# A change to a kernel

A Trainium2 kernel in raw Bass. Each change is traced through the code before it is run; then its result is given, and at the end why.

## The inputs

From the reference program:

~~~python
kernel_name = 'mk_conv_seq_d4_conv_nchw512_r2_d8dd5d'
~~~

The reference program's inputs, by name, type and shape:

~~~text
x: float32 [16, 256, 32, 32]
L0_conv_Wq: float32 [128, 256]
L0_conv_bq: float32 [128]
L0_conv_Wk: float32 [128, 256]
L0_conv_bk: float32 [128]
L0_conv_Wv: float32 [128, 256]
L0_conv_bv: float32 [128]
L0_conv_Wr: float32 [256, 128]
L0_conv_br: float32 [256]
L0_conv_gamma: float32 [256]
L0_conv_beta: float32 [256]
L0_conv_running_mean: float32 [256]
L0_conv_running_var: float32 [256]
L1_conv_gn_scale: float32 [256]
L1_conv_gn_bias: float32 [256]
L1_conv_w_qkv: float32 [768, 256]
L1_conv_b_qkv: float32 [768]
L1_conv_w_proj: float32 [256, 256]
L1_conv_b_proj: float32 [256]
L2_conv_norm1_w: float32 [256]
L2_conv_norm1_b: float32 [256]
L2_conv_kv_w: float32 [512, 256]
L2_conv_kv_b: float32 [512]
L2_conv_norm2_w: float32 [256]
L2_conv_norm2_b: float32 [256]
L2_conv_out_w: float32 [256, 256]
L2_conv_out_b: float32 [256]
L3_conv_bias: float32 [256]
L3_conv_up_filter: float32 [12]
L3_conv_down_filter: float32 [12]
~~~

## The kernel

This version passes the check below. Parts that the changes do not touch are left out, as marked.

~~~python
from contextlib import ExitStack
import concourse.bass as bass
from concourse import mybir
ALU = mybir.AluOpType
ACT = mybir.ActivationFunctionType
AX_X = mybir.AxisListType.X
F32 = mybir.dt.float32
F32R = mybir.dt.float32r
B, C, H, W = 16, 256, 32, 32
P = 128
CT = C // P
N = H * W
HALF = N // 2
NT = N // P
CR = C // 2
Q4 = 4
HEADS, DH = 8, 32
GROUPS4 = HEADS // Q4
UNITS = GROUPS4 * 2
STACK = 3 * DH
EPS = 1e-5
UPH = 2 * H
UPT = UPH // 2
TAPS = 12
REACH = 3
WIN = 2 * REACH + 1
ROOT2 = float(2.0 ** 0.5)
SLOPE = 0.2
VEC = {}
# ... lines 30 to 33 left out
NVEC = sum(n for _, n in VEC.values())
LEAD = 2
STEPS = UNITS * NT
SIDE = {
# ... lines 38 to 48 left out
OF_B, OF_J = ("q1", "k1", "v1"), ("l0", "corr", "soft", "av", "wr", "stats1", "norm1", "q0", "k0", "v0")
FIRST = [name for names in SIDE.values() for name in names if name.startswith(OF_J)]
def beside(n, i, j):
    for name in SIDE.get(n, ()):
        if name == "copy_x" or name.startswith(OF_B) or (i is not None and not name.startswith(OF_J)) \
                or (j is not None and name.startswith(OF_J)):
            yield name
START = 1
class Signal:
    def __init__(self, sem, per_image, size=1):
        self.sem, self.per_image, self.size = sem, per_image, size
    def __call__(self, image, k):
        image, away = image if isinstance(image, tuple) else (image, 0)
        return image * (self.per_image * self.size) + ((away * self.per_image + k) * self.size + START)
def number(image):
    return image[0] + image[1] if isinstance(image, tuple) else image
def chain_kernel(nc, x, weights, vectors, rows, filters, consts, out):
    with ExitStack() as ctx:
        def sb(name, shape, dt=F32, over=None):
            return (over or ctx).enter_context(nc.sbuf_tensor(name, shape, dt))
        looped = []
        def signal(name, per_image, size=1):
            made = Signal(ctx.enter_context(nc.semaphore(name)), per_image, size)
            if per_image:
                looped.append(made)
            return made
        ps = ctx.enter_context(nc.psum_tensor("ps", [P, 8, HALF], F32))
# ... lines 76 to 105 left out
        pick = sb("pick", [8 * Q4, 4, P])
        spare = sb("spare", [P, 1])
        xn1 = sb("xn1", [P, CT, N])
        ks = sb("ks", [P, HEADS, N], F32R)
        qs = sb("qs", [P, UNITS, Q4, HALF], F32R)
        vo = sb("vo", [P, NT, HEADS, DH])
        stat = sb("stat", [P, 2, 4 * Q4])
        rsum = sb("rsum", [P, 4 * Q4])
        mrow = sb("mrow", [4 * Q4, P], F32R)
        srow = sb("srow", [8 * Q4, 2, P])
        prob = sb("prob", [P, 2, Q4, HALF])
        recs = sb("recs", [P, HALF])
        att1 = sb("att1", [P, GROUPS4, N])
# ... lines 119 to 152 left out
        def v(name, i=0):
            at = VEC[name][0]
            return vec[:, at + i:at + i + 1]
        def vv(name):
            at, n = VEC[name]
            return vec[:, at:at + n]
        def both(at=6):
            return ps[:, at:at + 2, :].rearrange("p a n -> p (a n)")
        def gn_ps(n):
            return ps[:, 7 if n == 2 else 6, 0:2 * CT].rearrange("p (c s) -> p c s", s=2)
        consts_in = signal("consts_in", 0)
        prep_v = signal("prep_v", 0)
        prep_p = signal("prep_p", 0)
# ... lines 166 to 189 left out
        stack_ok = [signal(f"stack_ok{g}", 6 * Q4, 16) for g in range(GROUPS4)]
        v1_mm = signal("v1_mm", 2)
        v1_ok = signal("v1_ok", 4)
        max_mm = signal("max_mm", STEPS * 2)
        max_ok = signal("max_ok", STEPS * 2)
        sum_ok = signal("sum_ok", STEPS * 2)
        rec_ok = signal("rec_ok", UNITS)
        row_mm = signal("row_mm", UNITS)
        row_ok = signal("row_ok", UNITS * 2)
        row_in = signal("row_in", UNITS, 16)
# ... lines 200 to 202 left out
        spread_mm = signal("spread_mm", UNITS)
        spread_ok = signal("spread_ok", UNITS)
# ... lines 205 to 241 left out
                 (pick, consts["pick"]),
                 (up_h, filters["up_h"]), (up_w, filters["up_w"]), (dn_h, filters["dn_h"]), (dn_w, filters["dn_w"])]
        PREP_V = 27
        PREP_P = 4
        def periods(eng, first, period, last):
            first()
            period(0, None, 1)
            with eng.Fori(1, B - 1) as b:
                period((b, 0), (b, -1), (b, 1))
            period(B - 1, B - 2, None)
            last(B - 1)
        def copied(eng, n, *images):
            if n % 4 or not isinstance(images[0], tuple):
                return images
            register = eng.alloc_register(f"image_at_step{n}")
            eng.reg_mov(register, images[0][0])
            copy = eng.snap(register, min_val=1, max_val=B - 2)
            return [(copy, away) for _, away in images]
        def row_step(n, j):
            if n % NT != NT - 1 - LEAD:
                return None
            u = n // NT + 1
            return u if u < UNITS else (0 if j is not None else None)
        block = ctx.enter_context(nc.Block())
        @block.sync
        def _(sp):
            for made in looped:
                sp.sem_inc(made.sem, START)
            for dst, src in loads:
                sp.dma_start(dst[:, 0:WIN] if dst is dn_h else dst[tuple(slice(None) for _ in dst.shape)], src).then_inc(consts_in.sem, 16)
            def load(j):
                for ct in range(CT):
                    sp.dma_start(xb[:, ct, :], x[number(j), ct * P:(ct + 1) * P, :]).then_inc(x_in.sem, 16)
            def copy_x(b, i, j):
                if i is not None:
                    sp.wait_ge(xn2_ok.sem, xn2_ok(i, 2))
                sp.dma_start(xa[:, :, :], xb[:, :, :]).then_inc(xa_in.sem, 16)
                if j is not None:
                    sp.wait_ge(xa_in.sem, xa_in(b, 1))
                    load(j)
            def stack(b, before, g, part):
                sp.wait_ge(hi1_ok.sem, hi1_ok(b, 2 * g + part + 1))
                sp.wait_ge(lo1_ok.sem, lo1_ok(b, 2 * g + part + 1))
                if before is not None:
                    sp.wait_ge(s_mm.sem, s_mm(before, STEPS * Q4 // 2 * (g + 1)))
                for h in range(Q4):
                    for r, of in enumerate(((hi1, lo1, hi1), (hi1, hi1, lo1))[part]):
# ... lines 289 to 296 left out
                              .then_inc(stack_ok[g].sem, 16)
            def rows_in(b, u):
                sp.wait_ge(row_ok.sem, row_ok(b, 2 * u + 1))
                sp.dma_start(qs[STACK:STACK + 1, u, :, :].bitcast(F32), mrow[:, :].bitcast(F32))\
                    .then_inc(row_in.sem, 16)
            def store(i, ct):
                sp.wait_ge(o3_ok.sem, o3_ok(i, ct + 1))
                sp.dma_start(out[number(i), ct * P:(ct + 1) * P, :], o3[:, ct, :]).then_inc(stored.sem, 16)
            def side(name, b, i, j):
                if name == "copy_x":
                    copy_x(b, i, j)
                elif name in ("q1", "k1"):
                    stack(b, i, 1, int(name == "k1"))
                elif name in ("q0", "k0"):
                    stack(j, b, 0, int(name == "k0"))
                elif name in ("dn03", "dn13"):
                    store(i, int(name[2]))
            def first():
                load(0)
                for name in FIRST:
                    side(name, None, None, 0)
                rows_in(0, 0)
            def period(b, i, j):
                for n in range(STEPS):
                    b, i, j = copied(sp, n, b, i, j)
                    if n and row_step(n - 1, j) is not None:
                        u = row_step(n - 1, j)
                        rows_in(b if u else j, u)
                    for name in [*beside(2 * n, i, j), *beside(2 * n + 1, i, j)]:
                        side(name, b, i, j)
            def last(i):
                for names in SIDE.values():
                    for name in names:
                        if not name.startswith(OF_B + OF_J) and name != "copy_x":
                            side(name, None, i, None)
            periods(sp, first, period, last)
            sp.wait_ge(stored.sem, stored(B, 0))
        @block.gpsimd
        def _(pool):
            pool.memset(minus_half[:, :], -0.5).then_inc(prep_p.sem, 1)
            pool.wait_ge(prep_p.sem, 1)
            pool.memset(ks[STACK:STACK + 1, :, :].bitcast(F32), 1.0).then_inc(prep_p.sem, 1)
            pool.wait_ge(prep_p.sem, 2)
            pool.wait_ge(consts_in.sem, 16 * len(loads))
            pool.tensor_scalar(inv0[:, :], vv("var"), EPS, None, ALU.add).then_inc(prep_p.sem, 1)
            pool.wait_ge(prep_p.sem, 3)
            pool.tensor_tensor(inv0[:, :], inv0[:, :], minus_half[:, :], ALU.pow).then_inc(prep_p.sem, 1)
            def side(name, b, i, j):
                if name in ("norm1a", "norm2a", "norm3a"):
                    n = int(name[4]) - 1
                    pool.wait_ge(gn_v[n].sem, gn_v[n](j if n == 0 else i, 9))
                    pool.tensor_tensor(rstd[:, n, :], gve[:, n, :], minus_half[:, :], ALU.pow).then_inc(gn_p[n].sem, 1)
            def first():
                for name in FIRST:
                    side(name, None, None, 0)
            def period(b, i, j):
                for n in range(STEPS):
                    b, i, j = copied(pool, n, b, i, j)
                    for name in [*beside(2 * n, i, j), *beside(2 * n + 1, i, j)]:
                        side(name, b, i, j)
            def last(i):
                for names in SIDE.values():
                    for name in names:
                        if not name.startswith(OF_B + OF_J):
                            side(name, None, i, None)
            periods(pool, first, period, last)
        @block.vector
        def _(dve):
            dve.wait_ge(consts_in.sem, 16 * len(loads))
            dve.wait_ge(prep_p.sem, PREP_P)
            done = 0
            def prepared(ins):
                nonlocal done
                done += 1
                ins.then_inc(prep_v.sem, 1)
# ... lines 372 to 389 left out
            def stepper(n, i, k):
                def step(ins):
                    nonlocal k
                    k += 1
                    ins.then_inc(gn_v[n].sem, 1)
                def last():
                    dve.wait_ge(gn_v[n].sem, gn_v[n](i, k))
                return step, last
# ... lines 398 to 431 left out
            def apply_norm(n, dst, src, ok):
                for ct in range(CT):
                    dve.tensor_scalar(dst[:, ct, :], src[:, ct, :], ga[:, n, ct:ct + 1], gb[:, n, ct:ct + 1],
                                      ALU.mult, ALU.add).then_inc(ok.sem, 1)
            def turn(j, m):
                dst, pattern = ((qT0, "p (h w) -> p h w"), (kT0, "p (h w) -> p h w"), (vT0, "p (h w) -> p w h"))[m]
                dve.wait_ge(l0_sb.sem, l0_sb(j, m + 1))
                dve.transpose(dst[:, :, :], slots0[:, m % 2, :].rearrange(pattern, h=H)).then_inc(tr0.sem, 1)
# ... lines 440 to 447 left out
            def weights0(j):
                dve.wait_ge(exp0.sem, exp0(j, 1))
                dve.transpose(pT0, e0).then_inc(pT0_ok.sem, 1)
                dve.tensor_reduce(sum0[:, :], e0, AX_X, ALU.add).then_inc(sum0_ok.sem, 1)
                dve.wait_ge(sum0_ok.sem, sum0_ok(j, 1))
                dve.reciprocal(sum0[:, :], sum0[:, :]).then_inc(sum0_ok.sem, 1)
            def result0(j):
                dve.wait_ge(sum0_ok.sem, sum0_ok(j, 2))
                dve.wait_ge(av0.sem, av0(j, 1))
                dve.tensor_tensor(y0, ps[:, 6:8, :].rearrange("p a (c n) -> p (a c) n", n=32),
                                  sum0[:, :].unsqueeze(2).to_broadcast([P, 32, 32]), ALU.mult).then_inc(y0_ok.sem, 1)
                dve.wait_ge(y0_ok.sem, y0_ok(j, 1))
                dve.transpose(yc0[:, :, :].rearrange("p h w -> p w h"),
                              y0.rearrange("p c w -> p w c")).then_inc(yc0_ok.sem, 1)
            def residual0(j, ct):
                dve.wait_ge(wr_mm.sem, wr_mm(j, ct + 1))
                dve.scalar_tensor_tensor(out=xb[:, ct, :], in0=both(), scalar=inv0[:, ct:ct + 1], in1=xb[:, ct, :],
                                         op0=ALU.mult, op1=ALU.add).then_inc(res0.sem, 1)
                dve.wait_ge(res0.sem, res0(j, ct + 1))
                dve.tensor_scalar(xb[:, ct, :], xb[:, ct, :], add0[:, ct:ct + 1], None, ALU.add).then_inc(x1_ok.sem, 1)
            def low(b, g, part):
                k = 2 * g + part
                dve.wait_ge(hi1_ok.sem, hi1_ok(b, k + 1))
                dve.scalar_tensor_tensor(out=lo1[:, part, :], in0=both(), scalar=v("b_qk", k),
                                         in1=hi1[:, part, :].bitcast(F32), op0=ALU.add, op1=ALU.subtract)\
                    .then_inc(lo1_ok.sem, 1)
            def values_in(b, g):
                dve.wait_ge(v1_mm.sem, v1_mm(b, g + 1))
                for m in range(2):
                    dve.tensor_tensor(vo[:, 4 * m:4 * m + 4, g * Q4:(g + 1) * Q4, 0:DH],
                                      ps[:, 6 + m, :].rearrange("p (s h d) -> p s h d", s=4, d=DH),
                                      rowc[:, g * P:(g + 1) * P].rearrange("p (s h d) -> p s h d", s=1, d=DH)
                                      .to_broadcast([P, 4, Q4, DH]), ALU.add).then_inc(v1_ok.sem, 1)
            def max_steps(b, m, pair):
                k = 4 * (2 * (m % 2) + pair) + m % NT // 2
                dve.wait_ge(max_mm.sem, max_mm(b, 2 * m + pair + 1))
                dve.tensor_reduce(stat[:, 0, k:k + 1], both(2), AX_X, ALU.max, negate=True).then_inc(max_ok.sem, 1)
            def sums_in(b, u):
                dve.wait_ge(sum_ok.sem, sum_ok(b, 2 * NT * (u + 1)))
                dve.reciprocal(stat[:, 1, :], rsum[:, :]).then_inc(rec_ok.sem, 1)
            def rows_turned(b, u):
                dve.wait_ge(row_mm.sem, row_mm(b, u + 1))
                dve.wait_ge(row_in.sem, row_in(b, u))
                dve.tensor_copy(mrow[:, :], ps[0:4 * Q4, 2, 0:P]).then_inc(row_ok.sem, 1)
                dve.wait_ge(spread_mm.sem, spread_mm(b, u - 1))
                dve.tensor_copy(srow[:, u % 2, :], ps[0:8 * Q4, 2, 0:P]).then_inc(row_ok.sem, 1)
            def reciprocals_in(b, u):
                dve.wait_ge(spread_mm.sem, spread_mm(b, u + 1))
                dve.wait_ge(att_ok.sem, att_ok(b, u))
                dve.tensor_copy(recs[:, :], ps[:, 5, :]).then_inc(spread_ok.sem, 1)
            def normalise(b, u):
                g, th = u // 2, u % 2
                dve.wait_ge(av_mm.sem, av_mm(b, (u + 1) * NT))
                dve.wait_ge(spread_ok.sem, spread_ok(b, u + 1))
                dve.tensor_tensor(att1[:, g, th * HALF:(th + 1) * HALF], ps[:, 4, :], recs[:, :],
                                  ALU.mult).then_inc(att_ok.sem, 1)
            def residual1(i, ct):
                dve.wait_ge(proj_mm.sem, proj_mm(i, ct + 1))
                dve.wait_ge(xa_in.sem, xa_in(i, 1))
                dve.scalar_tensor_tensor(out=xa[:, ct, :], in0=both(), scalar=v("b_proj", ct), in1=xa[:, ct, :],
                                         op0=ALU.add, op1=ALU.add).then_inc(x2_ok.sem, 1)
            def kv_in(i, m):
                if m == 0:
                    dve.memset(v2[:, :, C:C + 1], 1.0).then_inc(ones2.sem, 1)
                for t in (2 * m, 2 * m + 1):
                    dve.wait_ge(kv_mm.sem, kv_mm(i, t + 1))
                    dve.tensor_tensor(k2[:, t, :], ps[:, 6 + t % 2, 0:C], rowc[:, C:2 * C], ALU.add).then_inc(kv_ok.sem, 1)
                    dve.tensor_tensor(v2[:, t, 0:C], ps[:, 6 + t % 2, C:2 * C], rowc[:, 2 * C:3 * C],
                                      ALU.add).then_inc(kv_ok.sem, 1)
            def k_maxima(i, b, m):
                if m == 0:
# ... lines 519 to 523 left out
            def q_maxima(m):
                at = slice(4 * m, 4 * m + 4)
                dve.tensor_reduce(rmx[:, at], k2[:, at, :], AX_X, ALU.max, negate=True).then_inc(rmx_ok.sem, 1)
            def k_maxima_joined(i):
                dve.wait_ge(cmt_mm.sem, cmt_mm(i, 1))
                dve.tensor_reduce(cmc[:, :], ps[:, 6, 0:C].rearrange("p (a n) -> p a n", a=CT), AX_X, ALU.max)\
                    .then_inc(cmc_ok.sem, 1)
            def spread_in(i):
                dve.wait_ge(cmb_mm.sem, cmb_mm(i, 1))
                dve.tensor_copy(cmx[:, :], ps[:, 7, 0:C]).then_inc(cmb_ok.sem, 1)
            def k_less_max(i, m):
                at = slice(4 * m, 4 * m + 4)
                dve.wait_ge(cmb_ok.sem, cmb_ok(i, 1))
                dve.wait_ge(qe_ok.sem, qe_ok(i, 4 * m + 4))
                dve.tensor_tensor(k2[:, at, :], k2[:, at, :], cmx[:, :].unsqueeze(1).to_broadcast([P, 4, C]),
                                  ALU.subtract).then_inc(ksub.sem, 1)
# ... lines 540 to 546 left out
            def context_in(i, ct):
                dve.wait_ge(ctx_mm.sem, ctx_mm(i, ct + 1))
                dve.reciprocal(crec[:, ct:ct + 1], ps[:, 6 + ct, C:C + 1]).then_inc(crec_ok.sem, 1)
                dve.wait_ge(crec_ok.sem, crec_ok(i, ct + 1))
                dve.tensor_scalar(ctx2[:, ct, :], ps[:, 6 + ct, 0:C], crec[:, ct:ct + 1], None,
                                  ALU.mult).then_inc(ctx_ok.sem, 1)
            def q_turned(i, m):
                for hf in range(2):
                    dve.wait_ge(qt_mm.sem, qt_mm(i, 2 * m + hf + 1))
                    dve.tensor_copy(qc[:, m, hf * HALF:(hf + 1) * HALF], ps[:, 6 + hf, :]).then_inc(qc_ok.sem, 1)
            def z_in(i, m):
                dve.wait_ge(z_mm.sem, z_mm(i, m + 1))
                dve.tensor_tensor(z3[:, 2 * m:2 * m + 2, :], ps[:, 6 + m % 2, :].rearrange("p (s c) -> p s c", s=2),
                                  b_z[:, :].unsqueeze(1).to_broadcast([P, 2, C]), ALU.add).then_inc(z_ok.sem, 1)
            def leaky(i, f):
                dve.wait_ge(relu_ok.sem, relu_ok(i, f + 1))
                tile = up3[:, 4 * (f % 8):4 * (f % 8) + 4, :].rearrange("p s c -> p (s c)")
                dve.scalar_tensor_tensor(out=tile, in0=ps[:, 6 + f % 2, :], scalar=SLOPE * ROOT2, in1=tile,
                                         op0=ALU.mult, op1=ALU.add).then_inc(up_ok.sem, 1)
# ... lines 566 to 639 left out
            def first():
                for name in FIRST:
                    side(name, None, None, 0)
                for m in range(NT):
                    max_steps(0, m, 0)
                    max_steps(0, m, 1)
                sums_in(0, 0)
                rows_turned(0, 0)
                for m in range(NT, NT + LEAD):
                    max_steps(0, m, 0)
                    max_steps(0, m, 1)
            def period(b, i, j):
                for n in range(STEPS):
                    b, i, j = copied(dve, n, b, i, j)
                    if n and row_step(n - 1, j) is not None:
                        u = row_step(n - 1, j)
                        sums_in(b if u else j, u)
                        rows_turned(b if u else j, u)
                    for pair in range(2):
                        m = n + NT + LEAD
                        if m < STEPS:
                            max_steps(b, m, pair)
                        elif j is not None:
                            max_steps(j, m - STEPS, pair)
                        of, u = (b, n // NT - 1) if n else (i, UNITS - 1)
                        if n % NT == 0 and of is not None:
                            if pair == 0:
                                reciprocals_in(of, u)
                            else:
                                normalise(of, u)
                        for name in beside(2 * n + pair, i, j):
                            side(name, b, i, j)
            def last(i):
                reciprocals_in(i, UNITS - 1)
                normalise(i, UNITS - 1)
                for names in SIDE.values():
                    for name in names:
                        if not name.startswith(OF_B + OF_J):
                            side(name, None, i, None)
            periods(dve, first, period, last)
        @block.scalar
        def _(act):
            act.wait_ge(consts_in.sem, 16 * len(loads))
            act.wait_ge(prep_v.sem, PREP_V + 1)
            def exponentials(b, i, n, pair):
                for h in (2 * pair, 2 * pair + 1):
                    k = Q4 * n + h
                    if h == 0:
                        if n > 0:
                            act.wait_ge(av_mm.sem, av_mm(b, n - 1))
                        elif i is not None:
                            act.wait_ge(av_mm.sem, av_mm(i, STEPS - 1))
                    act.wait_ge(s_mm.sem, s_mm(b, k + 1))
                    act.activation(prob[:, n % 2, h, :], ps[:, k % 2, :], ACT.Exp).then_inc(p_ok.sem, 1)
            def sums(b, m, pair):
                k = 4 * (2 * (m % 2) + pair) + m % NT // 2
                act.wait_ge(max_ok.sem, max_ok(b, 2 * m + pair + 1))
                act.activation(both(2), both(2), ACT.Exp, bias=stat[:, 0, k:k + 1], accum_out=rsum[:, k:k + 1])\
                    .then_inc(sum_ok.sem, 1)
            def qkv0(j, b, m):
                act.wait_ge(l0_mm.sem, l0_mm(j, m + 1))
                if m == 0 and b is not None:
                    act.wait_ge(stack_ok[1].sem, stack_ok[1](b, 6 * Q4))
                if m == 2:
                    act.wait_ge(tr0.sem, tr0(j, 1))
                act.activation(slots0[:, m % 2, :], both(), ACT.Identity, bias=v(("bq", "bk", "bv")[m]))\
                    .then_inc(l0_sb.sem, 1)
            def high(b, g, part):
                k = 2 * g + part
                act.wait_ge(qk1_mm.sem, qk1_mm(b, k + 1))
                if g == 1:
                    act.wait_ge(stack_ok[0].sem, stack_ok[0](b, 6 * Q4))
                act.activation(hi1[:, part, :], both(), ACT.Identity, bias=v("b_qk", k)).then_inc(hi1_ok.sem, 1)
            def side(name, b, i, j):
                digit = int(name[-1]) if name[-1].isdigit() else None
                if name in ("l0q", "l0k", "l0v"):
                    qkv0(j, b, "qkv".index(name[2]))
                elif name == "soft1":
                    act.wait_ge(sub0.sem, sub0(j, 1))
                    act.activation(e0, e0, ACT.Exp).then_inc(exp0.sem, 1)
                elif name in ("q0", "k0"):
                    high(j, 0, int(name == "k0"))
                elif name in ("q1", "k1"):
                    high(b, 1, int(name == "k1"))
                elif name in ("qe0", "qe1"):
                    act.wait_ge(rmx_ok.sem, rmx_ok(i, digit + 1))
                    for t in range(4 * digit, 4 * digit + 4):
                        act.activation(qe[:, t, :], k2[:, t, :], ACT.Exp, bias=rmx[:, t:t + 1],
                                       accum_out=qsum[:, t:t + 1]).then_inc(qe_ok.sem, 1)
                elif name in ("kexp0", "kexp1"):
                    at = slice(4 * digit, 4 * digit + 4)
                    act.wait_ge(ksub.sem, ksub(i, digit + 1))
                    act.activation(k2[:, at, :], k2[:, at, :], ACT.Exp).then_inc(ke_ok.sem, 1)
                elif name in ("o20", "o21"):
                    act.wait_ge(o2_mm.sem, o2_mm(i, digit + 1))
                    act.activation(o2[:, digit, :], both(), ACT.Copy).then_inc(o2_ok.sem, 1)
                elif name == "norm3b":
                    act.wait_ge(gn_v[2].sem, gn_v[2](i, 12))
                    for ct in range(CT):
                        act.activation(o2[:, ct, :], o2[:, ct, :], ACT.Gelu, bias=gb[:, 2, ct:ct + 1],
                                       scale=ga[:, 2, ct:ct + 1]).then_inc(g2_ok.sem, 1)
                elif name.startswith("up"):
                    for f in (2 * digit, 2 * digit + 1):
                        act.wait_ge(up_mm.sem, up_mm(i, f + 1))
                        act.activation(up3[:, 4 * (f % 8):4 * (f % 8) + 4, :].rearrange("p s c -> p (s c)"),
                                       ps[:, 6 + f % 2, :], ACT.Relu, scale=(1.0 - SLOPE) * ROOT2)\
                            .then_inc(relu_ok.sem, 1)
                elif name in ("dn03", "dn13"):
                    ct = int(name[2])
                    act.wait_ge(dn_mm.sem, dn_mm(i, ct + 1))
                    act.activation(o3[:, ct, :], both(), ACT.Copy).then_inc(o3_ok.sem, 1)
            def first():
                for name in FIRST:
                    side(name, None, None, 0)
                for m in range(NT + LEAD):
                    sums(0, m, 0)
                    sums(0, m, 1)
            def period(b, i, j):
                for n in range(STEPS):
                    b, i, j = copied(act, n, b, i, j)
                    for pair in range(2):
                        exponentials(b, i, n, pair)
                        m = n + NT + LEAD
                        if m < STEPS:
                            sums(b, m, pair)
                        elif j is not None:
                            sums(j, m - STEPS, pair)
                        for name in beside(2 * n + pair, i, j):
                            side(name, b, i, j)
            def last(i):
                for names in SIDE.values():
                    for name in names:
                        if not name.startswith(OF_B + OF_J):
                            side(name, None, i, None)
            periods(act, first, period, last)
        @block.tensor
        def _(pe):
            pe.wait_ge(consts_in.sem, 16 * len(loads))
            pe.wait_ge(prep_p.sem, PREP_P)
            pe.wait_ge(prep_v.sem, PREP_V + 1)
            def product(dst, pairs):
                for n, (lhsT, rhs) in enumerate(pairs):
                    ins = pe.matmul(dst, lhsT, rhs, start=(n == 0), stop=(n == len(pairs) - 1))
                return ins
            def both_halves(weights, src, signal):
                for hf in range(2):
                    ins = product(ps[:, 6 + hf, :], [(w, s[:, hf * HALF:(hf + 1) * HALF]) for w, s in zip(weights, src)])
                ins.then_inc(signal.sem, 1)
            def channel_tiles(t):
                return [t[:, ct, :] for ct in range(CT)]
            def average(n, i, matrix):
                pe.wait_ge(gn_v[n].sem, gn_v[n](i, 5))
                pe.matmul(gn_ps(n), matrix[:, :], mv[:, n, :, :], start=True, stop=True).then_inc(gn_mm[n].sem, 1)
            def logits(b, n, pair, i):
                u, s = n // NT, n % NT
                for h in (2 * pair, 2 * pair + 1):
                    k = Q4 * n + h
                    if k >= 2:
                        pe.wait_ge(p_ok.sem, p_ok(b, k - 1))
                    elif i is not None:
                        pe.wait_ge(p_ok.sem, p_ok(i, STEPS * Q4 + k - 1))
                    if s == 0 and h == 0:
                        pe.wait_ge(row_in.sem, row_in(b, u + 1))
                    pe.matmul(ps[:, k % 2, :], ks[0:STACK + 1, (u // 2) * Q4 + h, s * P:(s + 1) * P],
                              qs[0:STACK + 1, u, h, :], start=True, stop=True).then_inc(s_mm.sem, 1)
            def max_products(b, m, pair, i=None):
                u, s = m // NT, m % NT
                if m in (0, STEPS // 2) and pair == 0:
                    pe.wait_ge(stack_ok[u // 2].sem, stack_ok[u // 2](b, 6 * Q4))
                if m or pair:
                    pe.wait_ge(sum_ok.sem, sum_ok(b, 2 * m + pair))
                elif i is not None:
                    pe.wait_ge(sum_ok.sem, sum_ok(i, 2 * STEPS))
                head = 2 * (s % 2) + pair
                for e in range(2):
                    ins = pe.matmul(ps[:, 2 + e, :], qs[0:STACK, u, head, (s // 2) * P:(s // 2 + 1) * P],
                                    ks[0:STACK, (u // 2) * Q4 + head, e * HALF:(e + 1) * HALF],
                                    start=True, stop=True)
                ins.then_inc(max_mm.sem, 1)
            def rows(b, u):
                pe.wait_ge(rec_ok.sem, rec_ok(b, u + 1))
                pe.transpose(ps[0:8 * Q4, 2, 0:P], stat[:, :, :].rearrange("p a k -> p (a k)"), ident[:, :])\
                  .then_inc(row_mm.sem, 1)
            def rows_gone(b, u):
                pe.wait_ge(row_ok.sem, row_ok(b, 2 * u + 2))
            def values(b, n, i=None):
                u, s = n // NT, n % NT
                pe.wait_ge(p_ok.sem, p_ok(b, Q4 * n + Q4))
                if s == 0 and n > 0:
                    pe.wait_ge(att_ok.sem, att_ok(b, u))
                elif n == 0 and i is not None:
                    pe.wait_ge(att_ok.sem, att_ok(i, UNITS))
                for h in range(Q4):
                    ins = pe.matmul(ps[DH * h:DH * h + DH, 4, :], vo[:, s, (u // 2) * Q4 + h, :],
                                    prob[:, n % 2, h, :], start=(s == 0), stop=(s == NT - 1))
                ins.then_inc(av_mm.sem, 1)
            def spread(b, u):
                pe.wait_ge(spread_ok.sem, spread_ok(b, u))
                for t in range(4):
                    ins = pe.matmul(ps[:, 5, t * P:(t + 1) * P], pick[:, t, :], srow[:, u % 2, :], start=True, stop=True)
                ins.then_inc(spread_mm.sem, 1)
            def qkv0(b, i, j, m):
                if m == 0:
                    pe.wait_ge(x_in.sem, x_in(j, 2))
                    if i is not None:
                        pe.wait_ge(cmb_ok.sem, cmb_ok(i, 1))
                    elif b is not None:
                        pe.wait_ge(v1_ok.sem, v1_ok(b, 4))
                else:
                    pe.wait_ge(l0_sb.sem, l0_sb(j, m))
                both_halves([wq0[:, kt, m * CR:(m + 1) * CR] for kt in range(CT)], channel_tiles(xb), l0_mm)
            def one_column(bank):
                pe.matmul(ps[:, bank, 0:1], ident[:, :], ident[:, 0:1], start=True, stop=True)
            def scores0(j, q):
# ... lines 854 to 925 left out
            def maxima_turned(i):
                pe.wait_ge(cmx_ok.sem, cmx_ok(i, CT))
                for ct in range(CT):
                    ins = pe.transpose(ps[:, 6, ct * P:(ct + 1) * P], cmx[:, ct * P:(ct + 1) * P], ident[:, :])
                ins.then_inc(cmt_mm.sem, 1)
            def maxima_spread(i):
                pe.wait_ge(cmc_ok.sem, cmc_ok(i, 1))
                for ct in range(CT):
                    ins = pe.matmul(ps[:, 7, ct * P:(ct + 1) * P], cmc[:, ct:ct + 1].to_broadcast([P, P]),
                                    ident[:, :], start=True, stop=True)
                ins.then_inc(cmb_mm.sem, 1)
# ... lines 937 to 1012 left out
            def side(name, b, i, j):
                digit = int(name[-1]) if name[-1].isdigit() else None
                if name in ("l0q", "l0k", "l0v"):
                    qkv0(b, i, j, "qkv".index(name[2]))
                elif name.startswith("corr"):
                    scores0(j, digit)
                elif name.startswith("av"):
                    values0(i, j, digit)
                elif name in ("wr0", "wr1"):
                    wr(i, j, digit)
                elif name == "norm1a":
                    if i is not None:
                        pe.wait_ge(o2_ok.sem, o2_ok(i, 2))
                    average(0, j, avg8)
                elif name in ("q0", "k0"):
                    qk1(j, i, 0, int(name == "k0"))
                elif name in ("q1", "k1"):
                    qk1(b, i, 1, int(name == "k1"))
                elif name == "v0":
                    v1(j, i, 0)
                elif name == "v1":
                    v1(b, i, 1)
                elif name in ("proj0", "proj1"):
                    proj(b, i, digit)
                elif name == "norm2a":
                    if b is not None:
                        pe.wait_ge(v1_ok.sem, v1_ok(b, 4))
                    average(1, i, avg16)
                elif name == "norm3a":
                    if j is not None:
                        pe.wait_ge(lo1_ok.sem, lo1_ok(j, 1))
                    average(2, i, avg16)
                elif name.startswith("kv"):
                    kv(i, digit)
                elif name == "kmaxT":
                    maxima_turned(i)
                elif name == "spread":
                    maxima_spread(i)
                elif name in ("context0", "context1"):
                    context(i, j, digit)
                elif name in ("qT0", "qT1"):
                    q_turned(i, j, digit)
                elif name in ("o20", "o21"):
                    o2_product(i, j, digit)
                elif name.startswith("z"):
                    z_product(i, j, digit)
                elif name.startswith("up"):
                    for f in (2 * digit, 2 * digit + 1):
                        up(i, f)
                elif name.startswith("dn"):
                    down(i, int(name[2]), digit)
            def first():
                for name in FIRST:
                    side(name, None, None, 0)
                for m in range(NT):
                    max_products(0, m, 0)
                    max_products(0, m, 1)
                rows(0, 0)
                rows_gone(0, 0)
                for m in range(NT, NT + LEAD):
                    max_products(0, m, 0)
                    max_products(0, m, 1)
            def period(b, i, j):
                for n in range(STEPS):
                    b, i, j = copied(pe, n, b, i, j)
                    for pair in range(2):
                        logits(b, n, pair, i)
                        if pair == 0 and n and row_step(n - 1, j) is not None:
                            u = row_step(n - 1, j)
                            rows(b if u else j, u)
                            rows_gone(b if u else j, u)
                        m = n + NT + LEAD
                        if m < STEPS:
                            max_products(b, m, pair)
                        elif j is not None:
                            max_products(j, m - STEPS, pair, b)
                        if pair == 0 and (n or i is not None):
                            of, before = (b, n - 1) if n else (i, STEPS - 1)
                            if n % NT == 0:
                                spread(of, before // NT)
                            values(of, before, i)
                        for name in beside(2 * n + pair, i, j):
                            side(name, b, i, j)
            def last(i):
                spread(i, UNITS - 1)
                values(i, STEPS - 1)
                for names in SIDE.values():
                    for name in names:
                        if not name.startswith(OF_B + OF_J):
                            side(name, None, i, None)
            periods(pe, first, period, last)
def kernel(x, **w):
# ... lines 1105 to 1107 left out
    def tiles(a):
        a = np.asarray(a)
        return np.ascontiguousarray(a.reshape(-1, P, a.shape[-1]).transpose(1, 0, 2))
    def toeplitz(taps, index):
        padded = np.concatenate([np.asarray(taps)[::-1], np.zeros(1, np.float32)])
        return padded[np.where((index >= 0) & (index < TAPS), index, TAPS)]
# ... lines 1114 to 1154 left out
    ap = {k: nc.dram_tensor("in_" + k, t.shape, mybir.dt.from_np(t.dtype), kind="ExternalInput").ap()
          for k, t in arrays.items()}
    out = nc.dram_tensor("out", (B, C, N), F32, kind="ExternalOutput").ap()
# ... lines 1158 to 1161 left out
~~~

## The check

Each version is built for the chip and then run in the instruction-level simulator with its race detector on. The run must end, and the outputs must be finite and agree with the reference within bounds. A version can fail by a data race, a semaphore race, a deadlock, NaN or inf, wrong values, a read of memory that it has not written, or a refusal by the build. The simulator fills memory that was never written with NaN and refuses most reads of bytes that still belong to an earlier tile.

## Change 1, to the kernel above

~~~diff
--- before.py
+++ after.py
@@ -109,10 +109,13 @@
         ks = sb("ks", [P, HEADS, N], F32R)
         qs = sb("qs", [P, UNITS, Q4, HALF], F32R)
         vo = sb("vo", [P, NT, HEADS, DH])
+        mxh = sb("mxh", [P, 4 * Q4, 2])
+        sumh = sb("sumh", [P, 2, 4 * Q4, 2])
+        apart = sb("apart", [P, 4 * Q4, 2])
+        rsum = sb("rsum", [P, 4 * Q4])
         stat = sb("stat", [P, 2, 4 * Q4])
-        rsum = sb("rsum", [P, 4 * Q4])
         mrow = sb("mrow", [4 * Q4, P], F32R)
-        srow = sb("srow", [8 * Q4, 2, P])
+        srow = sb("srow", [8 * Q4, P])
         prob = sb("prob", [P, 2, Q4, HALF])
         recs = sb("recs", [P, HALF])
         att1 = sb("att1", [P, GROUPS4, N])
@@ -190,10 +193,12 @@
         stack_ok = [signal(f"stack_ok{g}", 6 * Q4, 16) for g in range(GROUPS4)]
         v1_mm = signal("v1_mm", 2)
         v1_ok = signal("v1_ok", 4)
-        max_mm = signal("max_mm", STEPS * 2)
-        max_ok = signal("max_ok", STEPS * 2)
-        sum_ok = signal("sum_ok", STEPS * 2)
-        rec_ok = signal("rec_ok", UNITS)
+        max_mm = signal("max_mm", STEPS * Q4)
+        max_ok = signal("max_ok", STEPS * Q4)
+        sum_ok = signal("sum_ok", STEPS * Q4)
+        join_v = signal("join_v", UNITS * 2)
+        apart_ok = signal("apart_ok", UNITS)
+        rec_ok = signal("rec_ok", UNITS * 3)
         row_mm = signal("row_mm", UNITS)
         row_ok = signal("row_ok", UNITS * 2)
         row_in = signal("row_in", UNITS, 16)
@@ -242,7 +247,8 @@
                  (pick, consts["pick"]),
                  (up_h, filters["up_h"]), (up_w, filters["up_w"]), (dn_h, filters["dn_h"]), (dn_w, filters["dn_w"])]
         PREP_V = 27
-        PREP_P = 4
+        PREP_P = 5
+        MAX_BANKS = (2, 3, 5)
         def periods(eng, first, period, last):
             first()
             period(0, None, 1)
@@ -257,11 +263,10 @@
             eng.reg_mov(register, images[0][0])
             copy = eng.snap(register, min_val=1, max_val=B - 2)
             return [(copy, away) for _, away in images]
-        def row_step(n, j):
-            if n % NT != NT - 1 - LEAD:
-                return None
-            u = n // NT + 1
-            return u if u < UNITS else (0 if j is not None else None)
+        def spread_bank(t):
+            return MAX_BANKS[(Q4 * NT * ((t + 1) % UNITS) + 2) % 3]
+        def turn_at(n):
+            return (n - 1) // NT + 1 if n % NT == NT - LEAD else None
         block = ctx.enter_context(nc.Block())
         @block.sync
         def _(sp):
@@ -297,7 +302,7 @@
                               .then_inc(stack_ok[g].sem, 16)
             def rows_in(b, u):
                 sp.wait_ge(row_ok.sem, row_ok(b, 2 * u + 1))
-                sp.dma_start(qs[STACK:STACK + 1, u, :, :].bitcast(F32), mrow[:, :].bitcast(F32))\
+                sp.dma_start(qs[STACK:STACK + 1, u % UNITS, :, :].bitcast(F32), mrow[:, :].bitcast(F32))\
                     .then_inc(row_in.sem, 16)
             def store(i, ct):
                 sp.wait_ge(o3_ok.sem, o3_ok(i, ct + 1))
@@ -319,9 +324,9 @@
             def period(b, i, j):
                 for n in range(STEPS):
                     b, i, j = copied(sp, n, b, i, j)
-                    if n and row_step(n - 1, j) is not None:
-                        u = row_step(n - 1, j)
-                        rows_in(b if u else j, u)
+                    t = turn_at(n)
+                    if t is not None and (t < UNITS or j is not None):
+                        rows_in(b, t)
                     for name in [*beside(2 * n, i, j), *beside(2 * n + 1, i, j)]:
                         side(name, b, i, j)
             def last(i):
@@ -337,9 +342,11 @@
             pool.wait_ge(prep_p.sem, 1)
             pool.memset(ks[STACK:STACK + 1, :, :].bitcast(F32), 1.0).then_inc(prep_p.sem, 1)
             pool.wait_ge(prep_p.sem, 2)
+            pool.memset(stat[:, :, :], 1.0).then_inc(prep_p.sem, 1)
+            pool.wait_ge(prep_p.sem, 3)
             pool.wait_ge(consts_in.sem, 16 * len(loads))
             pool.tensor_scalar(inv0[:, :], vv("var"), EPS, None, ALU.add).then_inc(prep_p.sem, 1)
-            pool.wait_ge(prep_p.sem, 3)
+            pool.wait_ge(prep_p.sem, 4)
             pool.tensor_tensor(inv0[:, :], inv0[:, :], minus_half[:, :], ALU.pow).then_inc(prep_p.sem, 1)
             def side(name, b, i, j):
                 if name in ("norm1a", "norm2a", "norm3a"):
@@ -480,21 +487,35 @@
                                       .to_broadcast([P, 4, Q4, DH]), ALU.add).then_inc(v1_ok.sem, 1)
             def max_steps(b, m, pair):
                 k = 4 * (2 * (m % 2) + pair) + m % NT // 2
-                dve.wait_ge(max_mm.sem, max_mm(b, 2 * m + pair + 1))
-                dve.tensor_reduce(stat[:, 0, k:k + 1], both(2), AX_X, ALU.max, negate=True).then_inc(max_ok.sem, 1)
-            def sums_in(b, u):
-                dve.wait_ge(sum_ok.sem, sum_ok(b, 2 * NT * (u + 1)))
+                for e in range(2):
+                    at = Q4 * m + 2 * pair + e
+                    dve.wait_ge(max_mm.sem, max_mm(b, at + 1))
+                    dve.tensor_reduce(mxh[:, k, e:e + 1], ps[:, MAX_BANKS[at % 3], :], AX_X, ALU.max,
+                                      negate=True).then_inc(max_ok.sem, 1)
+            def maxima_joined(b, t):
+                dve.wait_ge(max_ok.sem, max_ok(b, Q4 * NT * (t + 1)))
+                dve.wait_ge(row_mm.sem, row_mm(b, t))
+                dve.tensor_tensor(stat[:, 0, :].bitcast(F32R), mxh[:, :, 0], mxh[:, :, 1], ALU.min).then_inc(join_v.sem, 1)
+                dve.wait_ge(join_v.sem, join_v(b, 2 * t + 1))
+                dve.tensor_tensor(apart[:, :, :], stat[:, 0, :].unsqueeze(2).to_broadcast([P, 4 * Q4, 2]), mxh[:, :, :],
+                                  ALU.subtract).then_inc(join_v.sem, 1)
+            def sums_joined(b, t):
+                dve.wait_ge(row_mm.sem, row_mm(b, t + 1))
+                dve.wait_ge(apart_ok.sem, apart_ok(b, t + 1))
+                dve.tensor_tensor(apart[:, :, :], apart[:, :, :], sumh[:, t % 2, :, :], ALU.mult).then_inc(rec_ok.sem, 1)
+                dve.wait_ge(rec_ok.sem, rec_ok(b, 3 * t + 1))
+                dve.tensor_tensor(rsum[:, :], apart[:, :, 0], apart[:, :, 1], ALU.add).then_inc(rec_ok.sem, 1)
+                dve.wait_ge(rec_ok.sem, rec_ok(b, 3 * t + 2))
                 dve.reciprocal(stat[:, 1, :], rsum[:, :]).then_inc(rec_ok.sem, 1)
-            def rows_turned(b, u):
-                dve.wait_ge(row_mm.sem, row_mm(b, u + 1))
-                dve.wait_ge(row_in.sem, row_in(b, u))
+            def rows_turned(b, t):
+                dve.wait_ge(row_mm.sem, row_mm(b, t + 1))
+                dve.wait_ge(row_in.sem, row_in(b, t))
                 dve.tensor_copy(mrow[:, :], ps[0:4 * Q4, 2, 0:P]).then_inc(row_ok.sem, 1)
-                dve.wait_ge(spread_mm.sem, spread_mm(b, u - 1))
-                dve.tensor_copy(srow[:, u % 2, :], ps[0:8 * Q4, 2, 0:P]).then_inc(row_ok.sem, 1)
+                dve.tensor_copy(srow[:, :], ps[0:8 * Q4, 2, 0:P]).then_inc(row_ok.sem, 1)
             def reciprocals_in(b, u):
                 dve.wait_ge(spread_mm.sem, spread_mm(b, u + 1))
                 dve.wait_ge(att_ok.sem, att_ok(b, u))
-                dve.tensor_copy(recs[:, :], ps[:, 5, :]).then_inc(spread_ok.sem, 1)
+                dve.tensor_copy(recs[:, :], ps[:, spread_bank(u + 1), :]).then_inc(spread_ok.sem, 1)
             def normalise(b, u):
                 g, th = u // 2, u % 2
                 dve.wait_ge(av_mm.sem, av_mm(b, (u + 1) * NT))
@@ -643,34 +664,36 @@
                 for m in range(NT):
                     max_steps(0, m, 0)
                     max_steps(0, m, 1)
-                sums_in(0, 0)
+                maxima_joined(0, 0)
                 rows_turned(0, 0)
+                sums_joined(0, 0)
                 for m in range(NT, NT + LEAD):
                     max_steps(0, m, 0)
                     max_steps(0, m, 1)
             def period(b, i, j):
                 for n in range(STEPS):
                     b, i, j = copied(dve, n, b, i, j)
-                    if n and row_step(n - 1, j) is not None:
-                        u = row_step(n - 1, j)
-                        sums_in(b if u else j, u)
-                        rows_turned(b if u else j, u)
+                    t = turn_at(n)
+                    if t is not None:
+                        if t < UNITS or j is not None:
+                            maxima_joined(b, t)
+                        rows_turned(b, t)
                     for pair in range(2):
                         m = n + NT + LEAD
                         if m < STEPS:
                             max_steps(b, m, pair)
                         elif j is not None:
                             max_steps(j, m - STEPS, pair)
+                        if t is not None and pair == 0:
+                            reciprocals_in(b, t - 1)
+                        elif t is not None and (t < UNITS or j is not None):
+                            sums_joined(b, t)
                         of, u = (b, n // NT - 1) if n else (i, UNITS - 1)
-                        if n % NT == 0 and of is not None:
-                            if pair == 0:
-                                reciprocals_in(of, u)
-                            else:
-                                normalise(of, u)
+                        if n % NT == 0 and pair == 0 and of is not None:
+                            normalise(of, u)
                         for name in beside(2 * n + pair, i, j):
                             side(name, b, i, j)
             def last(i):
-                reciprocals_in(i, UNITS - 1)
                 normalise(i, UNITS - 1)
                 for names in SIDE.values():
                     for name in names:
@@ -693,9 +716,15 @@
                     act.activation(prob[:, n % 2, h, :], ps[:, k % 2, :], ACT.Exp).then_inc(p_ok.sem, 1)
             def sums(b, m, pair):
                 k = 4 * (2 * (m % 2) + pair) + m % NT // 2
-                act.wait_ge(max_ok.sem, max_ok(b, 2 * m + pair + 1))
-                act.activation(both(2), both(2), ACT.Exp, bias=stat[:, 0, k:k + 1], accum_out=rsum[:, k:k + 1])\
-                    .then_inc(sum_ok.sem, 1)
+                for e in range(2):
+                    at = Q4 * m + 2 * pair + e
+                    bank = MAX_BANKS[at % 3]
+                    act.wait_ge(max_ok.sem, max_ok(b, at + 1))
+                    act.activation(ps[:, bank, :], ps[:, bank, :], ACT.Exp, bias=mxh[:, k, e:e + 1],
+                                   accum_out=sumh[:, m // NT % 2, k, e:e + 1]).then_inc(sum_ok.sem, 1)
+            def halves(b, t):
+                act.wait_ge(join_v.sem, join_v(b, 2 * t + 2))
+                act.activation(apart[:, :, :], apart[:, :, :], ACT.Exp).then_inc(apart_ok.sem, 1)
             def qkv0(j, b, m):
                 act.wait_ge(l0_mm.sem, l0_mm(j, m + 1))
                 if m == 0 and b is not None:
@@ -754,11 +783,16 @@
                 for m in range(NT + LEAD):
                     sums(0, m, 0)
                     sums(0, m, 1)
+                    if m == NT - 1:
+                        halves(0, 0)
             def period(b, i, j):
                 for n in range(STEPS):
                     b, i, j = copied(act, n, b, i, j)
                     for pair in range(2):
                         exponentials(b, i, n, pair)
+                        t = turn_at(n)
+                        if t is not None and pair == 0 and (t < UNITS or j is not None):
+                            halves(b, t)
                         m = n + NT + LEAD
                         if m < STEPS:
                             sums(b, m, pair)
@@ -806,22 +840,33 @@
                 u, s = m // NT, m % NT
                 if m in (0, STEPS // 2) and pair == 0:
                     pe.wait_ge(stack_ok[u // 2].sem, stack_ok[u // 2](b, 6 * Q4))
-                if m or pair:
-                    pe.wait_ge(sum_ok.sem, sum_ok(b, 2 * m + pair))
-                elif i is not None:
-                    pe.wait_ge(sum_ok.sem, sum_ok(i, 2 * STEPS))
                 head = 2 * (s % 2) + pair
                 for e in range(2):
-                    ins = pe.matmul(ps[:, 2 + e, :], qs[0:STACK, u, head, (s // 2) * P:(s // 2 + 1) * P],
-                                    ks[0:STACK, (u // 2) * Q4 + head, e * HALF:(e + 1) * HALF],
-                                    start=True, stop=True)
-                ins.then_inc(max_mm.sem, 1)
-            def rows(b, u):
-                pe.wait_ge(rec_ok.sem, rec_ok(b, u + 1))
+                    k = Q4 * m + 2 * pair + e
+                    if k >= 3:
+                        pe.wait_ge(sum_ok.sem, sum_ok(b, k - 2))
+                    elif i is not None:
+                        pe.wait_ge(sum_ok.sem, sum_ok(i, STEPS * Q4 - (1, 0, 2)[k]))
+                    if k % (Q4 * NT) == 2 and (u > 0 or i is not None):
+                        pe.wait_ge(spread_ok.sem, spread_ok(b, u - 1))
+                    pe.matmul(ps[:, MAX_BANKS[k % 3], :], qs[0:STACK, u, head, (s // 2) * P:(s // 2 + 1) * P],
+                              ks[0:STACK, (u // 2) * Q4 + head, e * HALF:(e + 1) * HALF],
+                              start=True, stop=True).then_inc(max_mm.sem, 1)
+            def turn(b, t, joined=True):
+                if joined:
+                    pe.wait_ge(sum_ok.sem, sum_ok(b, Q4 * NT * (t + 1)))
+                    pe.wait_ge(join_v.sem, join_v(b, 2 * t + 1))
+                else:
+                    pe.wait_ge(sum_ok.sem, sum_ok(b, Q4 * STEPS))
+                pe.wait_ge(rec_ok.sem, rec_ok(b, 3 * t))
                 pe.transpose(ps[0:8 * Q4, 2, 0:P], stat[:, :, :].rearrange("p a k -> p (a k)"), ident[:, :])\
                   .then_inc(row_mm.sem, 1)
-            def rows_gone(b, u):
-                pe.wait_ge(row_ok.sem, row_ok(b, 2 * u + 2))
+                pe.wait_ge(row_ok.sem, row_ok(b, 2 * t + 2))
+            def spread(t):
+                for a in range(4):
+                    ins = pe.matmul(ps[:, spread_bank(t), a * P:(a + 1) * P], pick[:, a, :], srow[:, :],
+                                    start=True, stop=True)
+                ins.then_inc(spread_mm.sem, 1)
             def values(b, n, i=None):
                 u, s = n // NT, n % NT
                 pe.wait_ge(p_ok.sem, p_ok(b, Q4 * n + Q4))
@@ -833,11 +878,6 @@
                     ins = pe.matmul(ps[DH * h:DH * h + DH, 4, :], vo[:, s, (u // 2) * Q4 + h, :],
                                     prob[:, n % 2, h, :], start=(s == 0), stop=(s == NT - 1))
                 ins.then_inc(av_mm.sem, 1)
-            def spread(b, u):
-                pe.wait_ge(spread_ok.sem, spread_ok(b, u))
-                for t in range(4):
-                    ins = pe.matmul(ps[:, 5, t * P:(t + 1) * P], pick[:, t, :], srow[:, u % 2, :], start=True, stop=True)
-                ins.then_inc(spread_mm.sem, 1)
             def qkv0(b, i, j, m):
                 if m == 0:
                     pe.wait_ge(x_in.sem, x_in(j, 2))
@@ -1067,8 +1107,7 @@
                 for m in range(NT):
                     max_products(0, m, 0)
                     max_products(0, m, 1)
-                rows(0, 0)
-                rows_gone(0, 0)
+                turn(0, 0)
                 for m in range(NT, NT + LEAD):
                     max_products(0, m, 0)
                     max_products(0, m, 1)
@@ -1077,10 +1116,10 @@
                     b, i, j = copied(pe, n, b, i, j)
                     for pair in range(2):
                         logits(b, n, pair, i)
-                        if pair == 0 and n and row_step(n - 1, j) is not None:
-                            u = row_step(n - 1, j)
-                            rows(b if u else j, u)
-                            rows_gone(b if u else j, u)
+                        t = turn_at(n)
+                        if pair == 0 and t is not None:
+                            turn(b, t, t < UNITS or j is not None)
+                            spread(t)
                         m = n + NT + LEAD
                         if m < STEPS:
                             max_products(b, m, pair)
@@ -1088,13 +1127,10 @@
                             max_products(j, m - STEPS, pair, b)
                         if pair == 0 and (n or i is not None):
                             of, before = (b, n - 1) if n else (i, STEPS - 1)
-                            if n % NT == 0:
-                                spread(of, before // NT)
                             values(of, before, i)
                         for name in beside(2 * n + pair, i, j):
                             side(name, b, i, j)
             def last(i):
-                spread(i, UNITS - 1)
                 values(i, STEPS - 1)
                 for names in SIDE.values():
                     for name in names:
~~~

### Trace

1. Hunks in order.
- Buffers: new `mxh`, `sumh`, `apart`; `rsum` moves; `srow` loses its factor 2.
- Signals: `max_mm/max_ok/sum_ok` go to 128 per image, `rec_ok` to 12; new `join_v` (8) and `apart_ok` (4).
- Constants: `PREP_P = 5`, `MAX_BANKS = (2, 3, 5)`; `row_step` becomes `spread_bank` and `turn_at`.
- SP: `rows_in(b, t)` with `u % UNITS`.
- Pool: memset of `stat`.
- DVE: per-half maxima, `maxima_joined`, `sums_joined`, one `srow`, `recs` from a rotating bank, `normalise` moved to pair 0.
- ACT: per-half sums, `halves`.
- PE: per-half products, `turn`, `spread(t)`; the old `rows`, `rows_gone` and `spread` go, with their `rec_ok(u + 1)`, `row_ok` and `spread_ok(b, u)` waits.

2. Space. Added per partition: `mxh` 16*2*4 = 128 bytes, `sumh` 256, `apart` 128, together 512. `srow` drops from 2*128*4 = 1024 to 512. The net is zero.

3. Preparation. Pool increments: `minus_half` 1, `ks` row 2, `stat` 3, `inv0` add 4, pow 5. The pow waits for 4, and DVE and PE wait for `PREP_P` = 5. The first transpose reads all 32 columns of `stat`; columns 16..31 hold the memset 1.0, so nothing unwritten is read.

4. Does the bank rotation free each bank? Product k uses `MAX_BANKS[k % 3]` and waits `sum_ok(b, k - 2)`, so sum k-3 is done. Across images the last ks are 125 (bank 5), 126 (bank 2), 127 (bank 3). k=0 in bank 2 needs 127 = 128-1; k=1 in bank 3 needs 128-0; k=2 in bank 5 needs 126 = 128-2. The tuple `(1, 0, 2)` agrees.

5. The turn. `turn_at(n)` gives n=6→1, 14→2, 22→3, 30→4. At n=6 products through m=15 are issued (k up to 63), and `turn` waits `sum_ok(b, 64)`; all three banks are then idle. The transpose into bank 2 is read by two DVE copies, and PE waits `row_ok(b, 2t + 2)` before touching any bank again. At n=30 with a next image, `sum_ok(b, 160)` means the next image's 32, and its m=0..7 have been issued. In the last image the wait is 128, which is met.

6. Does the spread bank collide with the next products? `spread_bank(1)`: 66%3=0, bank 2; next k=64 in bank 3, 65 in 5, 66 in 2. `spread_bank(2)`: 98%3=2, bank 5; next 96 in 2, 97 in 3, 98 in 5. `spread_bank(3)`: 2%3=2, bank 5; next image's k=0,1,2 in 2,3,5. `spread_bank(4)`: 34%3=1, bank 3; next 32 in 5, 33 in 2, 34 in 3. Each time the colliding product has `k % 32 == 2` and waits `spread_ok(b, u - 1)`: u=2 waits count 1, set by `reciprocals_in(b, 0)`; u=3 waits 2; u=0 of j gives 4-1 = 3 of b; u=1 of j gives 4 of b. The PSUM page demands a guard by bank, and these waits supply it.

7. Is there a cycle at n=6? PE issues logits pair 0, then waits `join_v(b, 3)`. DVE opens n=6 with `maxima_joined`, needing its own `max_ok` 64 and `row_mm(b, 1)` from turn 0. PE transposes, DVE copies, PE spreads and issues k=64, 65. DVE does `max_steps` pair 0, then `reciprocals_in(b, 0)`, which releases k=66 of pair 1. ACT runs exponentials on logits issued before the turn, then `halves` on `join_v(b, 4)`, then the sums for 64 and 65. DVE reaches `sums_joined` after pair 1 with `apart_ok(b, 2)` already coming. No edge points backward. In `first`, turn 0 needs `sum_ok` 32, `join_v` 1, `rec_ok` 0, and ACT places `halves(0, 0)` after m=7, with `row_ok` freeing m=8.

8. Semaphore totals. `join_v` 2 per turn, `rec_ok` 3 per turn, `apart_ok` 1; t=4 of b is t=0 of the next image, and (b+1)*8+1 matches `join_v(b, 9)`. At the very end the joined parts are skipped, and `turn` with `joined=False` waits `rec_ok(b, 12)`, produced at t=3. Every signal still has one incrementing engine.

9. `stat`. Row 0 is overwritten after `row_mm(b, t)`, so transpose t-1 has read it. Row 1 is rewritten after `row_mm(b, t + 1)`. Turn t thus carries maxima of t and reciprocals of t-1; `reciprocals_in(b, t - 1)` uses exactly those. The rows of `pick` keep the old 32-row layout.

10. `mxh` and `sumh`. At n=6 `mxh` holds unit 1 complete; m=16 overwrites only after DVE's wait for `max_mm`, which PE raises behind its `row_ok(b, 2t + 2)` wait and so behind DVE's reads, and ACT's bias reads are finished because `sum_ok` 64 preceded the turn. Sums of unit 2 write `sumh` slot 0, last read by `sums_joined(·, 0)`, whose multiply DVE waited on through `rec_ok(b, 3t + 1)` before issuing later maxima. Slot parity survives images since UNITS is 4.

11. `apart`: the subtract waits `join_v(b, 2t + 1)`, ACT waits 2t+2, the multiply waits `apart_ok`, the add and reciprocal wait on `rec_ok`. Next overwriting follows the add, already waited on.

12. `srow` with one slot: is the removed `spread_mm` wait missed? The copy waits `row_mm(b, t + 1)`; that transpose follows spread(t-1) on PE, and the tensor page says matmuls complete in program order. DVE also met `spread_mm` in `reciprocals_in(b, t - 2)`. `mrow` is kept by `row_in(b, t)`.

13. Row DMA. At t=4 slot 0 of `qs` is rewritten after `row_ok`, which follows a transpose queued behind all logits of unit 0. Logits at n=8 wait `row_in(b, 2)`, written by t=1.

14. Arithmetic. `mxh` holds -max of each half; `min` gives -max overall; `stat - mxh` is max_e - max, at most 0; its exponential scales each half sum. `stat` rounded to F32R is also what goes into `mrow`, so sum and logits share one offset. The total stays near or above 1, so the reciprocal is finite.

15. Moved `normalise`: at n=8 pair 0 it waits `av_mm(b, 8)`, from values(7), issued on PE in pair 0 after products that only need DVE's earlier work. Values(8) at n=9 waits `att_ok(b, 1)`. `recs` is rewritten after `att_ok(b, u)`.

16. Operands. ACT and DVE touch PSUM in fp32; Pool touches only SBUF; each two-input DVE op has SBUF inputs starting at partition 0. The left-out parts (side, stack, qk1, proj, context) could touch bank 5, but no printed line outside the rotation does.

17. Forecast: no fault was found. The riskiest access is the product with `k % 32 == 2` entering the bank just used by `spread(t)`; `pe.wait_ge(spread_ok.sem, spread_ok(b, u - 1))` closes it. A pass is expected.

Verdict before the run: it passes the check (chance of passing: 85 in 100).

### Result

The version passed the check.

## Why change 1 passed

A near version deadlocked:

~~~text
DeadlockException: Deadlock detected!
simulate(): machine quiescent with 65 timeline(s) still parked — deadlock:
  core 0 I-184: parked on SemWait { wait: SyncWait { sync_type: semaphore, id: 131, ant_name: Some("hi1_ok"), wait_mode: sem_ge_imm, wait_value: Some(4), wait_reg: None }, receive_overhead_ns: 0 }
  core 0 I-3084: parked on SemWait { wait: SyncWait { sync_type: semaphore, id: 138, ant_name: Some("max_ok"), wait_mode: sem_ge_imm, wait_value: Some(36), wait_reg: None }, receive_overhead_ns: 8 }
[cut]
~~~

From that version to this one:

~~~diff
--- before.py
+++ after.py
@@ -265,5 +265,5 @@
             return [(copy, away) for _, away in images]
         def spread_bank(t):
-            return MAX_BANKS[(Q4 * NT * (t % UNITS) + 2) % 3]
+            return MAX_BANKS[(Q4 * NT * ((t + 1) % UNITS) + 2) % 3]
         def turn_at(n):
             return (n - 1) // NT + 1 if n % NT == NT - LEAD else None
@@ -849,5 +849,5 @@
                         pe.wait_ge(sum_ok.sem, sum_ok(i, STEPS * Q4 - (1, 0, 2)[k]))
                     if k % (Q4 * NT) == 2 and (u > 0 or i is not None):
-                        pe.wait_ge(spread_ok.sem, spread_ok(b, u))
+                        pe.wait_ge(spread_ok.sem, spread_ok(b, u - 1))
                     pe.matmul(ps[:, MAX_BANKS[k % 3], :], qs[0:STACK, u, head, (s // 2) * P:(s // 2 + 1) * P],
                               ks[0:STACK, (u // 2) * Q4 + head, e * HALF:(e + 1) * HALF],
~~~

The easiest place to break is the bank that `spread(t)` fills. It is the bank of product `k = 32*((t + 1) % UNITS) + 2`, the third product issued after the turn, so one wait must hold that product until `reciprocals_in(b, t - 1)` has copied it. The rule is from the code: unit u reuses the bank of `spread(u - 1)`, so the count is `spread_ok(b, u - 1)`.

For unit 1 of the first image no spread has run. The count is 0, the value is `START` = 1, and the wait passes at once. Unit 2 needs count 1, which DVE supplies at n=6 before pair 1.

The near version asked `spread_ok(b, u)`. At k=34, in `first`, PE then needed count 1, but `reciprocals_in(0, 0)` lies in the period, behind `first` on DVE. The message fits: `max_ok` at 36 is `max_ok(0, 35)`, ACT's sum for k=34, whose product never issued. The `hi1_ok` wait at 4 is likely a consequence on SP. The part of the message shown here does not include the PE wait itself.

The other differing line moves the bank by one unit. With `t % UNITS`, t=1 would use bank 3, where k=64 lands with no `spread_ok` wait. That fault was not run alone.

On a chip. No chip run of this version is shown, and a pass in the simulator leaves that open.

The trace in hindsight. The forecast was right. Step 6 decided it: its four spread banks 2, 5, 5, 3 and its counts 1, 2, 3, 4 recount correctly. It omitted the first image's u=1, k=34, the very wait where the near version stopped; step 7 cleared `first` without naming that wait, which count 0 and `START` satisfy.

Step 8 is false: "Every signal still has one incrementing engine". SP also adds `START` to every looped signal, so `max_mm`, for one, is raised by SP and PE.

Step 16 left bank 5 in the left-out parts open; the pass settles that doubt for the simulator only, as it does the cycle question of step 7.

To carry over. When a rotating PSUM bank is lent to another product, compute which later product reuses it, and check its wait count on the first trip too, where the lender has not yet run and the releasing instruction may lie behind the same prologue.
